# A change to a kernel

A Trainium2 kernel in raw Bass. Each change is traced through the code before it is run; then its result is given, and at the end why.

## The reference

~~~python
import numpy as np
import jax
import jax.numpy as jnp
def _softmax(x, axis=-1):
    return jax.nn.softmax(x, axis=axis)
def _gelu(x):
    return jax.nn.gelu(x, approximate=True)
def _silu(x):
    return jax.nn.silu(x)
def _sigmoid(x):
    return jax.nn.sigmoid(x)
def _layernorm(x, axis=-1, eps=1e-5):
    m = jnp.mean(x, axis=axis, keepdims=True)
    v = jnp.var(x, axis=axis, keepdims=True)
    return (x - m) / jnp.sqrt(v + eps)
def _scatter_add(tgt, idx, src, axis=0):
    return tgt.at[idx].add(src)
def _segment_sum(src, seg, n):
    return jax.ops.segment_sum(src, seg, n)
kernel_name = 'mk_adj_preln_d1_adj_256_335a5b'
def setup_inputs(seed: int = 0):
    np.random.seed(seed)
    _w = jnp.asarray
    def _rec_inputs():
        import jax
        import jax.numpy as jnp
        _gk = jax.random.key(seed)
        x = -0.000929 + 1 * jax.random.normal(jax.random.fold_in(_gk, 1), (8192, 256), jnp.float32)
        _a = jax.random.bernoulli(jax.random.fold_in(_gk, 2), 0.00390625, (8192, 8192))
        _a = jnp.logical_or(_a, jnp.eye(8192, dtype=bool))
        _af = _a.astype(jnp.float32)
        _af = _af * jax.random.uniform(jax.random.fold_in(_gk, 3), (8192, 8192), jnp.float32, 0.05, 1)
        adj = _af
        return x, adj
    x, adj = _rec_inputs()
    def _L0_gnn_setup():
        import jax, jax.numpy as jnp
        import numpy as np
        N = 4096
        IN = 256
        H = 8
        D = 32
        ALPHA = 0.2
        key = jax.random.key(seed)
        ks = jax.random.split(key, 9)
        xav = lambda k, sh: jax.random.normal(k, sh, jnp.float32) * np.float32(np.sqrt(2.0 / (sh[0] + sh[-1])))
        return {'x': jax.random.normal(ks[0], (N, IN), jnp.float32), 'adj_matrix': jax.random.uniform(ks[1], (N, N), jnp.float32), 'W': xav(ks[2], (H * D, IN)), 'We': xav(ks[3], (H, 1)), 'be': jnp.zeros((H,), jnp.float32), 'a_src': xav(ks[4], (H, D)), 'a_dst': xav(ks[5], (H, D)), 'Wr': xav(ks[6], (H * D, IN)), 'br': jnp.zeros((H * D,), jnp.float32)}
    _L0_gnn_all = _L0_gnn_setup()
    _L0_gnn_in = {k: v for k, v in _L0_gnn_all.items() if k in ('W', 'We', 'be', 'a_src', 'a_dst', 'Wr', 'br', )}
    del _L0_gnn_all
    return {
        "x": x,
        "adj": adj,
        "L0_gnn_W": _L0_gnn_in["W"],
        "L0_gnn_We": _L0_gnn_in["We"],
        "L0_gnn_be": _L0_gnn_in["be"],
        "L0_gnn_a_src": _L0_gnn_in["a_src"],
        "L0_gnn_a_dst": _L0_gnn_in["a_dst"],
        "L0_gnn_Wr": _L0_gnn_in["Wr"],
        "L0_gnn_br": _L0_gnn_in["br"],
    }
def reference(x, adj, L0_gnn_W, L0_gnn_We, L0_gnn_be, L0_gnn_a_src, L0_gnn_a_dst, L0_gnn_Wr, L0_gnn_br):
    import jax
    import jax.numpy as jnp
    def _L0_gnn_ref(x, adj_matrix, W, We, be, a_src, a_dst, Wr, br):
        import jax, jax.numpy as jnp
        import numpy as np
        N = 4096
        IN = 256
        H = 8
        D = 32
        ALPHA = 0.2
        n = x.shape[0]
        h = (x @ W.T).reshape(n, H, D)
        s_src = jnp.einsum('nhd,hd->nh', h, a_src)
        s_dst = jnp.einsum('nhd,hd->nh', h, a_dst)
        attn = s_src[:, None, :] + s_dst[None, :, :]
        attn = attn + adj_matrix[:, :, None] * We[:, 0] + be
        mask = (adj_matrix > 0)[:, :, None]
        attn = jnp.where(mask, attn, -jnp.inf)
        attn = jax.nn.leaky_relu(attn, ALPHA)
        attn = jax.nn.softmax(attn, axis=1)
        h_out = jnp.einsum('ijh,jhd->ihd', attn, h).reshape(n, H * D)
        return h_out + x @ Wr.T + br
    h = jnp.maximum(_layernorm(x, axis=-1), 0.0)
    x = x + _L0_gnn_ref(h, adj, L0_gnn_W, L0_gnn_We, L0_gnn_be, L0_gnn_a_src, L0_gnn_a_dst, L0_gnn_Wr, L0_gnn_br)
    return x
_drawn_inputs = setup_inputs
def setup_inputs(seed=0):
    import zlib
    import numpy as np
    out = dict(_drawn_inputs(seed))
    spreads = {'L0_gnn_be': (0.0, 0.8), 'L0_gnn_br': (0.0, 0.1)}
    factors = {'L0_gnn_We': 3.947, 'L0_gnn_a_src': 2.776}
    for name, (base, spread) in spreads.items():
        noise = np.random.default_rng([zlib.crc32(name.encode()), seed]).standard_normal(out[name].shape)
        drawn = base * np.exp(spread * noise) if base else spread * noise
        out[name] = jnp.asarray(drawn.astype(out[name].dtype))
    for name, factor in factors.items():
        out[name] = (out[name] * factor).astype(out[name].dtype)
    return out
~~~

## The kernel

This version passes the check below. Parts that the changes do not touch are left out, as marked.

~~~python
import concourse.bass as bass
from concourse import mybir
from contextlib import ExitStack
F32 = mybir.dt.float32
BF16 = mybir.dt.bfloat16
U32 = mybir.dt.uint32
I32 = mybir.dt.int32
ALU = mybir.AluOpType
ACT = mybir.ActivationFunctionType
AX = mybir.AxisListType
P = 128
ALPHA = 0.2
EPS = 1e-5
SEG = 256
SLOTS = 64
SHORT = 48
MID = 56
FIRM = 40
GS = 16
NG = SLOTS // GS
NS = SHORT // GS
SHARE = 12
ROWS = 2 * SHORT + SLOTS - SHORT
CODE = 8192
PAD = -3.0e38
FLOOR = -5.0e37
CHUNK = 64
MAIN, SLOW = 0, 1
def build(nc, x, adj, W, We, be, a_src, a_dst, Wr, br, out):
    N, IN = x.shape
    H, D = a_src.shape
    E = D + 1
    C = H * E
    CS = C + H
    T = N // P
    NSEG = N // SEG
    KC = IN // P
    HC = H // KC
    XQ = 4
    CNT = 512
    NCNT = N // CNT
    NCH = N // CHUNK
    h_rows = nc.dram_tensor("h_rows", (N, C), F32, kind="Internal").ap()
    ht_rows = nc.dram_tensor("ht_rows", (N, IN), F32, kind="Internal").ap()
    ctx = ExitStack()
    with ctx:
        def sb(name, shape, dt=F32):
            return ctx.enter_context(nc.sbuf_tensor(name, shape, dt))
        def ps(name, shape):
            return ctx.enter_context(nc.psum_tensor(name, shape, F32))
        def sem(name):
            return ctx.enter_context(nc.semaphore(name))
        ident = sb("ident", [P, P])
        ones = sb("ones", [1, P])
        br_row = sb("br_row", [1, IN])
# ... lines 56 to 61 left out
        used = [T * IN]
        def before(*shape):
            n = 1
            for k in shape:
                n *= k
            used[0] += n
            flat = gath[:, used[0] - n:used[0]]
            return flat.rearrange("p (a b) -> p a b", a=shape[0]) if len(shape) == 2 else flat
        w_nat, wr_nat = before(KC, IN), before(KC, IN)
        w_t = before(KC, CS)
        stats = before(T, 6)
        hn, h_t = before(2, IN), before(4, IN)
        h_row = before(4, C)
        mom, rstd, nmr = before(3, T), before(T), before(T)
        seg_i = before(NSEG, 8).bitcast(I32)
        be_row = before(H)
        adj_t = sb("adj_t", [P, 2, N])
        seg_base = sb("seg_base", [P, NSEG * 8])
        row_i = sb("row_i", [P, 1], I32)
        row_id = sb("row_id", [P, 1])
        top_v = sb("top_v", [P, NSEG * 8])
        top_j = sb("top_j", [P, NSEG * 8], U32)
        key_hi = sb("key_hi", [P, NSEG * 8], U32)
        key_lo = sb("key_lo", [P, NSEG * 8], U32)
        code = top_j
        col = key_lo[:, :].bitcast(F32)
        junk = key_hi[:, :].bitcast(F32)
        list_hi = sb("list_hi", [P, SLOTS], U32)
        list_lo = sb("list_lo", [P, SLOTS], U32)
        nb, vhi = key_hi[:, 0:SLOTS], key_hi[:, SLOTS:2 * SLOTS]
        own = key_lo[:, 0:SLOTS].bitcast(F32)
        pen = sb("pen", [P, 2, SLOTS])
        vlist = sb("vlist", [P, 2, SLOTS], U32)
        idx = sb("idx", [P, 2, SLOTS], U32)
        score0 = sb("score0", [P, 2, SLOTS * H])
        sgn = sb("sgn", [P, CNT], BF16)
# ... lines 98 to 110 left out
        gmax = sb("gmax", [P, H])
# ... lines 112 to 114 left out
        x_tile = sb("x_tile", [P, 2, IN])
        ht_in = sb("ht_in", [P, 2, IN])
        o_buf = sb("o_buf", [P, 2, IN])
# ... lines 118 to 120 left out
        p_b = [ps(f"p_b{i}", [P, IN]) for i in range(2)]
# ... lines 122 to 124 left out
        cells = gath[:, :].rearrange("p (a e) -> p a e", e=E)
        def row(b, s):
            return b * SHORT + s if s < SHORT else SHORT + s
# ... lines 128 to 135 left out
        norm_ok = sem("norm_ok")
        hn_ok = sem("hn_ok")
        tr_ok = sem("tr_ok")
        ht_ok = sem("ht_ok")
        mm_ok = sem("mm_ok")
        hrow_ok = sem("hrow_ok")
        h_st = [sem(f"h_st{i}") for i in range(2)]
        ht_st = [sem(f"ht_st{i}") for i in range(2)]
        base_ok = sem("base_ok")
        adj_in = [sem(f"adj_in{i}") for i in range(2)]
        segs_done = sem("segs_done")
        count_ok = sem("count_ok")
        kept_ok = sem("kept_ok")
# ... lines 149 to 151 left out
        rows_in = [[sem(f"rows_in{b}_{g}") for g in range(NG)] for b in range(2)]
        z_ok = sem("z_ok")
        p_ok = sem("p_ok")
        w_ok = sem("w_ok")
        sum_ok = sem("sum_ok")
# ... lines 157 to 160 left out
        x_ld = [sem(f"x_ld{i}") for i in range(2)]
# ... lines 162 to 167 left out
        sl_x = sem("sl_x")
# ... lines 169 to 177 left out
        passed = {k: sem(f"passed_{k}") for k in ("sp", "pool", "act", "dve", "pe")}
        def wait_reg(eng, name, sm, value):
            eng.wait_ge(sm, value)
            eng.sem_inc(passed[name], 1)
        block = ctx.enter_context(nc.Block())
        @block.sync
        def _(sp):
# ... lines 185 to 194 left out
            sp.dma_start(adj_t[:, 0, :], adj[0:P, :]).then_inc(adj_in[0], 16)
            xt = x.rearrange("(t p) c -> p t c", p=P)
            for q in range(XQ):
                a, b = q * T // XQ, (q + 1) * T // XQ
                sp.dma_start(x_sb[:, a:b, :], xt[:, a:b, :]).then_inc(x_in[q], 16)
            sp.dma_start(adj_t[:, 1, :], adj[P:2 * P, :]).then_inc(adj_in[1], 16)
            with sp.Fori(0, T // 4) as i:
                for q in range(2):
                    pair = bass.ds((4 * i + 2 * q) * P, 2 * P)
                    wait_reg(sp, "sp", ht_ok, 4 * i + 2 * q + 4)
                    sp.dma_start(ht_rows[pair, :].rearrange("(k p) c -> p k c", p=P),
                                 h_t[:, 2 * q:2 * q + 2, :]).then_inc(ht_st[q], 16)
                    wait_reg(sp, "sp", hrow_ok, 4 * i + 2 * q + 4)
                    sp.dma_start(h_rows[pair, :].rearrange("(k p) c -> p k c", p=P),
                                 h_row[:, 2 * q:2 * q + 2, :]).then_inc(h_st[q], 16)
            for q in range(2):
                sp.wait_ge(ht_st[q], 16 * (T // 4) + 16)
            def load_x(t, b):
                wait_reg(sp, "sp", o_ok, t + 1)
                sp.dma_start(x_tile[:, b, :], x[bass.ds(t * P, P), :]).then_inc(x_ld[b], 16)
                sp.dma_start(ht_in[:, b, :], ht_rows[bass.ds(t * P, P), :]).then_inc(ht_ld[b], 16)
            def load_adj(t, b):
                wait_reg(sp, "sp", segs_done, t + 1)
                wait_reg(sp, "sp", count_ok, t + 1)
                sp.dma_start(adj_t[:, b, :], adj[bass.ds((t + 2) * P, P), :]).then_inc(adj_in[b], 16)
            def store_o(t, b):
                wait_reg(sp, "sp", o_ok, t + 3)
                sp.dma_start(out[bass.ds(t * P, P), :], o_buf[:, b, :]).then_inc(o_st[b], 16)
            load_x(0, 0)
            load_adj(0, 0)
# ... lines 225 to 240 left out
            with sp.If(flagged > 0):
                with sp.Fori(0, T) as t:
                    flag = sp.value_load(todo[0:1, t, 0:1], min_val=0, max_val=1)
                    nth = sp.value_load(todo[0:1, t, 1:2], min_val=0, max_val=T)
                    with sp.If(flag > 0):
                        wait_reg(sp, "sp", sl_free, nth * NCH + 1)
                        sp.dma_start(x_tile[:, 0, :], x[bass.ds(t * P, P), :]).then_inc(sl_x, 16)
                        sp.dma_start(ht_in[:, 0, :], ht_rows[bass.ds(t * P, P), :]).then_inc(sl_ht, 16)
                        with sp.Fori(0, NCH) as i:
                            wait_reg(sp, "sp", sl_free, nth * NCH + i + 1)
                            sp.dma_start(slots[:, 0:CHUNK, :],
                                         h_rows[bass.ds(i * CHUNK, CHUNK), :].partition_broadcast(P)).then_inc(sl_h, 16)
                            sp.dma_start(v_in, adj[bass.ds(t * P, P), bass.ds(i * CHUNK, CHUNK)]).then_inc(sl_v, 16)
                        wait_reg(sp, "sp", sl_o, nth + 1)
                        sp.dma_start(out[bass.ds(t * P, P), :], o_buf[:, 0, :]).then_inc(sl_st, 16)
                        wait_reg(sp, "sp", sl_st, 16 * nth + 32)
        @block.gpsimd
        def _(pool):
            nc.gpsimd.memset(ident[:, :], 0.0).then_inc(base_ok, 1)
            nc.gpsimd.memset(ones[:, :], 1.0).then_inc(consts, 1)
            nc.gpsimd.iota(seg_i[:, :, :], [[SEG, NSEG], [0, 8]], base=CODE, channel_multiplier=0).then_inc(base_ok, 1)
            nc.gpsimd.iota(row_i[:, :], [[0, 1]], base=0, channel_multiplier=1).then_inc(base_ok, 1)
            pool.wait_ge(base_ok, 3)
            nc.gpsimd.affine_select(out=ident[:, :], in_=ident[:, :], compare_op=ALU.not_equal, fill=1.0,
                                    base=0, pattern=[[-1, P]], channel_multiplier=1).then_inc(consts, 1)
            nc.gpsimd.memset(gath[:, used[0]:ROWS * C], 0.0).then_inc(consts, 1)
            for b in range(2):
                pool.wait_ge(h_st[b], 16 * (T // 4) + 16)
                pool.wait_ge(ht_st[b], 16 * (T // 4) + 16)
            def gather(b, s):
                pool.indirect_dma_start(slots[:, row(b, s), :], None, h_rows[:, :],
                                        bass.IndirectOffsetOnAxis(ap=idx[:, b, s:s + 1], axis=0)
                                        ).then_inc(rows_in[b][s // GS], 16)
            def gather_tile(t, b):
                wait_reg(pool, "pool", list_ok, t + 1)
                longest = pool.value_load(plan[0:1, b, 0:1], min_val=0, max_val=SLOTS)
                for s in range(SLOTS):
                    if s < FIRM:
                        if s % GS == 0:
                            wait_reg(pool, "pool", sum_ok, NG * t + s // GS + 1)
                        gather(b, s)
                    else:
                        with pool.If(longest > s):
                            if s % GS == 0:
                                wait_reg(pool, "pool", sum_ok, NG * t + 2 * NG)
                            gather(b, s)
            with pool.Fori(0, T // 2) as i:
# ... lines 288 to 290 left out
        def _(act):
            def count(t, b, loads):
                wait_reg(act, "act", adj_in[b], loads)
                wait_reg(act, "act", kept_ok, t + 1)
                for q in range(NCNT):
                    act.drain()
                    nc.scalar.activation(sgn[:, :], adj_t[:, b, q * CNT:(q + 1) * CNT], ACT.Relu)
                    act.drain()
                    last = nc.scalar.activation(sgn[:, :], sgn[:, :], ACT.Sign,
                                                accum_out=npos[:, b, q:q + 1])
                last.then_inc(count_ok, 1)
# ... lines 302 to 305 left out
            def norm(t, b):
                wait_reg(act, "act", tr_ok, t + 1)
                nc.scalar.activation(hn[:, b, :], x_sb[:, t, :], ACT.Relu, scale=rstd[:, bass.ds(t, 1)],
                                     bias=nmr[:, bass.ds(t, 1)]).then_inc(hn_ok, 1)
            def evacuate(t, b, i):
                wait_reg(act, "act", mm_ok, t + 3)
                if b % 2 == 0:
                    wait_reg(act, "act", h_st[b // 2], 16 * i + 16)
                nc.scalar.activation(s_src[:, t, :], p_a[b % 2][:, C:CS], ACT.Copy)
                nc.scalar.activation(h_row[:, b, :], p_a[b % 2][:, 0:C], ACT.Copy).then_inc(hrow_ok, 1)
# ... lines 316 to 325 left out
            def score_edges(t, b):
                wait_reg(act, "act", v_ok, t + 1)
                s0 = score0[:, b, :].rearrange("p (s h) -> p s h", h=H)
                for h in range(H):
                    last = nc.scalar.activation(s0[:, :, h], vlist[:, b, :].bitcast(F32), ACT.Identity,
                                                scale=we_row[:, h:h + 1], bias=s_src[:, t, h:h + 1])
                last.then_inc(score0_ok, 1)
            def exps(t, b):
                wait_reg(act, "act", z_ok, t + 1)
                wait_reg(act, "act", sum_ok, NG * t + 2 * NG)
                nc.scalar.activation(cells[:, b * SHORT * H:(b + 1) * SHORT * H, D], z[:, 0:SHORT * H], ACT.Exp)
                nc.scalar.activation(cells[:, 2 * SHORT * H:, D], z[:, SHORT * H:], ACT.Exp).then_inc(p_ok, 1)
                act.drain()
                for a in range(row(b, SHORT - SHARE) * H, row(b, SHORT - 1) * H + H):
                    last = nc.scalar.activation(cells[:, a, 0:D], cells[:, a, 0:D], ACT.Copy, scale=cells[:, a, D:E])
                last.then_inc(a_ok, 1)
            act.wait_ge(src_ok, 1)
            act.wait_ge(consts, 3)
# ... lines 344 to 355 left out
            with act.If(flagged > 0):
                with act.Fori(0, T) as t:
                    flag = act.value_load(todo[0:1, t, 0:1], min_val=0, max_val=1)
                    nth = act.value_load(todo[0:1, t, 1:2], min_val=0, max_val=T)
                    with act.If(flag > 0):
                        with act.Fori(0, NCH) as i:
                            wait_reg(act, "act", sl_z, nth * NCH + i + 1)
                            nc.scalar.activation(cells[:, 0:CHUNK * H, D], score0[:, 0, :], ACT.Exp)
                            nc.scalar.activation(corr[:, :], dmax[:, :], ACT.Exp).then_inc(sl_p, 1)
        @block.tensor
        def _(pe):
            def turn(t):
                wait_reg(pe, "pe", kept_ok, t + 3)
                nc.tensor.transpose(p_st[0:1, 0:P], kept[:, 0:1], ident[:, :])
                nc.tensor.transpose(p_st[0:1, P:2 * P], kept[:, 1:2], ident[:, :]).then_inc(worst_tr, 1)
            pe.wait_ge(consts, 2)
            pe.wait_ge(w_in, 16 * (5 + 2 * KC))
            n = 0
            for nat in (w_nat, wr_nat):
                for c in range(KC):
                    for k in range(KC):
                        if n >= 2:
                            pe.wait_ge(wtr_used, n - 1)
                        nc.tensor.transpose(p_tr[n % 2][:, 0:P], nat[:, c, k * P:(k + 1) * P],
                                            ident[:, :]).then_inc(wtr_ok, 1)
                        n += 1
            pe.wait_ge(diag_ok, 1)
# ... lines 383 to 389 left out
            def tr(t, b):
                wait_reg(pe, "pe", hn_ok, t + 1)
                wait_reg(pe, "pe", ht_ok, t + 1)
                for k in range(KC):
                    last = nc.tensor.transpose(p_tr[b][:, k * P:(k + 1) * P], hn[:, b, k * P:(k + 1) * P], ident[:, :])
                last.then_inc(tr_ok, 1)
            def project(t, b):
                wait_reg(pe, "pe", ht_ok, t + 3)
                wait_reg(pe, "pe", hrow_ok, t + 1)
                for k in range(KC):
                    last = nc.tensor.matmul(p_a[b % 2][:, :], h_t[:, b, k * P:(k + 1) * P], w_t[:, k, :],
                                            start=(k == 0), stop=(k == KC - 1))
                last.then_inc(mm_ok, 1)
# ... lines 403 to 411 left out
            def part(t, b, g, stop, n, size=GS):
                wait_reg(pe, "pe", w_ok, NG * t + g + 1)
                if g == NS - 1:
                    wait_reg(pe, "pe", a_ok, t + 1)
                for s in range(g * GS, g * GS + size):
                    last = nc.tensor.matmul(p_a[b][:, 0:C], ident[:, :], slots[:, row(b, s), :],
                                            start=(s == 0), stop=(stop and s == g * GS + size - 1))
                last.then_inc(sum_ok, n)
            def residual(b):
                for k in range(KC):
                    nc.tensor.matmul(p_b[b][:, :], ht_in[:, b, k * P:(k + 1) * P], wr_t[:, k, :],
                                     start=(k == 0), stop=False)
                return nc.tensor.matmul(p_b[b][:, :], ones[0:1, :], br_row[0:1, :], start=False, stop=True)
            def sums(t, b, i):
                wait_reg(pe, "pe", list_ok, t + 1)
                longest = pe.value_load(plan[0:1, b, 0:1], min_val=0, max_val=SLOTS)
                wait_reg(pe, "pe", o_ok, t + 1)
                wait_reg(pe, "pe", ht_ld[b], 16 * i + 16)
                residual(b)
                for g in range(NS - 1):
                    part(t, b, g, False, 1)
                with pe.If(longest > SHORT):
                    part(t, b, NS - 1, False, 1)
                    with pe.If(longest > MID):
                        part(t, b, NS, True, 1)
                    with pe.Else():
                        part(t, b, NS, True, 1, MID - SHORT)
                with pe.Else():
                    part(t, b, NS - 1, True, 1 + NG - NS)
            with pe.Fori(0, T // 2 - 1) as i:
                for b in range(2):
# ... lines 443 to 448 left out
            flagged = pe.value_load(total[0:1, 0:1], min_val=0, max_val=T)
            with pe.If(flagged > 0):
                with pe.Fori(0, T) as t:
                    flag = pe.value_load(todo[0:1, t, 0:1], min_val=0, max_val=1)
                    nth = pe.value_load(todo[0:1, t, 1:2], min_val=0, max_val=T)
                    with pe.If(flag > 0):
                        wait_reg(pe, "pe", sl_ht, 16 * nth + 16)
                        residual(0).then_inc(sl_res, 1)
                        with pe.Fori(0, NCH) as i:
                            wait_reg(pe, "pe", sl_p, nth * NCH + i + 1)
                            wait_reg(pe, "pe", sl_w, nth * NCH + i + 1)
                            for s in range(CHUNK):
                                last = nc.tensor.matmul(p_a[0][:, 0:C], ident[:, :], slots[:, s, :],
                                                        start=(s == 0), stop=(s == CHUNK - 1))
                            last.then_inc(sl_sum, 1)
        @block.vector
        def _(v):
            V = nc.vector
            def bc(ap, shape, axis):
                return ap.unsqueeze(axis).broadcast_to(shape)
            for sm, n in ((tr_ok, 2), (ht_ok, 2), (mm_ok, 2), (hrow_ok, 2), (kept_ok, 2),
                          (o_ok, 2), (sum_ok, 2 * NG), (sl_free, 1), (sl_st, 16),
                          *((st, 16) for st in (*h_st, *ht_st, *o_st))):
                v.sem_inc(sm, n)
            V.memset(a_diag[:, :, :], 0.0)
            V.memset(cum[:, :, :], 0.0)
            V.memset(z[:, :], 0.0)
            V.memset(ords[:, :], 0.0)
            v.wait_ge(w_in, 16 * (5 + 2 * KC))
            v.drain()
            for n in range(2):
                for c in range(KC):
                    for q in range(HC):
                        r = slice(q * D, (q + 1) * D)
# ... lines 483 to 496 left out
                        n += 1
            for k in range(KC):
                v.wait_ge(wtr_ok, n + k + 1)
                V.tensor_copy(w_t[:, k, C:CS], p_b[k][:, 0:H])
                V.tensor_copy(heads[:, k, :, D], p_b[k][:, H:2 * H]).then_inc(wtr_used, 1)
            v.wait_ge(base_ok, 3)
            V.tensor_copy(seg_base[:, :], seg_i[:, :, :].rearrange("p n k -> p (n k)"))
            V.tensor_copy(row_id[:, :], row_i[:, :])
            def f(ap):
                return ap.bitcast(F32)
            def pack(t, b, loads):
                wait_reg(v, "dve", adj_in[b], loads)
                for n in range(NSEG):
                    V.max(top_v[:, 8 * n:8 * n + 8], adj_t[:, b, n * SEG:(n + 1) * SEG])
                v.drain()
                for n in range(NSEG):
                    last = V.max_index(top_j[:, 8 * n:8 * n + 8], top_v[:, 8 * n:8 * n + 8],
                                       adj_t[:, b, n * SEG:(n + 1) * SEG])
                last.then_inc(segs_done, 1)
                v.drain()
                V.tensor_tensor(col, top_j[:, :], seg_base[:, :], ALU.add)
                V.tensor_scalar(junk, top_v[:, :], 0.0, 0.0, ALU.is_gt, ALU.add, accum_out=kept[:, 0:1])
                V.tensor_scalar(top_v[:, :], top_v[:, :], 0.0, None, ALU.max)
                v.drain()
                V.scalar_tensor_tensor(code[:, :], top_v[:, :], 0.0, col, ALU.is_gt, ALU.mult)
                v.drain()
                V.tensor_scalar(key_hi[:, :], code[:, :], 16, None, ALU.logical_shift_left)
                v.drain()
                bits = top_v[:, :].bitcast(U32)
                V.scalar_tensor_tensor(key_lo[:, :], bits, 0xFFFF, key_hi[:, :], ALU.bitwise_and, ALU.bitwise_or)
                v.drain()
                V.scalar_tensor_tensor(key_hi[:, :], bits, 16, key_hi[:, :], ALU.logical_shift_right, ALU.bitwise_or)
                v.drain()
                def largest(r, extra=()):
                    s = slice(8 * r, 8 * r + 8)
                    for lst, key in ((list_hi, key_hi), (list_lo, key_lo)):
                        V.max(f(lst[:, s]), f(key[:, :]))
                    for step in extra:
                        step()
                def strike(r, extra=()):
                    s = slice(8 * r, 8 * r + 8)
                    for lst, key in ((list_hi, key_hi), (list_lo, key_lo)):
                        V.match_replace(f(key[:, :]), f(lst[:, s]), f(key[:, :]), 0.0)
                    for step in extra:
                        step()
                def rank(r, between=(), after=()):
                    largest(r, between)
                    v.drain()
                    strike(r, after)
                    v.drain()
                def counted_row():
                    wait_reg(v, "dve", count_ok, t + 1)
                    V.tensor_reduce(kept[:, 1:2], npos[:, b, :], axis=AX.X, op=ALU.add)
                def lost():
                    V.tensor_tensor(kept[:, 1:2], kept[:, 1:2], kept[:, 0:1], ALU.not_equal)
                def flag_row():
                    V.scalar_tensor_tensor(kept[:, 1:2], kept[:, 0:1], float(SLOTS), kept[:, 1:2],
                                           ALU.is_gt, ALU.max).then_inc(kept_ok, 1)
                def longest_row():
                    wait_reg(v, "dve", worst_tr, t + 1)
                    V.tensor_reduce(worst[:, :], p_st[0:1, :].rearrange("p (a q) -> p a q", q=P), axis=AX.X, op=ALU.max)
                def flag_tile():
                    V.tensor_copy(flags[0:1, bass.ds(t, 1)], worst[:, 1:2])
                    V.tensor_scalar(cut[:, 0:1], worst[:, 0:1], float(SLOTS), None, ALU.min)
                def parts_over():
                    for n, g in enumerate((NS - 1, NS)):
                        V.tensor_scalar(cut[:, n + 1:n + 2], cut[:, 0:1], float(-GS * g),
                                        FIRM % GS if n == 0 else 0.0, ALU.add, ALU.max)
                def parts_count():
                    V.tensor_scalar(cut[:, 1:], cut[:, 1:], float(GS), 16.0, ALU.min, ALU.mult)
                def counted():
                    V.tensor_tensor(cum[:, b, 1:], cum[:, b, 1:], cut[:, 1:], ALU.add)
                    V.tensor_copy(cum[:, b, 0:1], cut[:, 0:1])
                def make_plan():
                    V.tensor_copy(plan[:, b, :], cum[:, b, :]).then_inc(plan_self, 1)
# ... lines 572 to 578 left out
                largest(last)
                wait_reg(v, "dve", plan_self, t + 1)
                longest = v.value_load(plan[0:1, b, 0:1], min_val=0, max_val=SLOTS)
                v.drain()
                with v.If(longest > SHORT):
# ... lines 584 to 591 left out
                    with v.Else():
                        V.memset(list_hi[:, MID:], 0)
                        V.memset(list_lo[:, MID:], 0)
                with v.Else():
                    V.memset(list_hi[:, SHORT:], 0)
                    V.memset(list_lo[:, SHORT:], 0)
                v.drain()
                V.tensor_scalar(vhi, list_hi[:, :], 0xFFFF, 16, ALU.bitwise_and, ALU.logical_shift_left)
                V.tensor_scalar(nb, list_hi[:, :], 16, CODE - 1, ALU.logical_shift_right, ALU.bitwise_and)
                V.tensor_scalar(own, f(list_hi[:, :]), 0.0, row_id[:, 0:1], ALU.is_equal, ALU.mult)
                V.tensor_scalar(pen[:, b, :], f(list_hi[:, :]), 0.0, PAD, ALU.is_equal, ALU.mult)
                v.drain()
                V.scalar_tensor_tensor(vlist[:, b, :], list_lo[:, :], 0xFFFF, vhi,
                                       ALU.bitwise_and, ALU.bitwise_or).then_inc(v_ok, 1)
                V.tensor_tensor(idx[:, b, :], nb, own, ALU.add).then_inc(list_ok, 1)
                V.tensor_scalar(row_id[:, :], row_id[:, :], float(P), None, ALU.add)
            v.drain()
            pack(0, 0, 16)
            for q in range(XQ):
                v.wait_ge(x_in[q], 16)
                with v.Fori(q * T // XQ, (q + 1) * T // XQ) as t:
                    V.bn_stats(stats[:, t, :], x_sb[:, t, :])
            v.drain()
            V.tensor_tensor(mom[:, 0, :], stats[:, :, 1], stats[:, :, 4], ALU.add)
            V.tensor_tensor(mom[:, 1, :], stats[:, :, 2], stats[:, :, 5], ALU.add)
            V.tensor_tensor(mom[:, 2, :], stats[:, :, 1], stats[:, :, 4], ALU.subtract)
            v.drain()
            V.tensor_tensor(mom[:, 2, :], mom[:, 2, :], mom[:, 2, :], ALU.mult)
            V.tensor_scalar(mom[:, 0, :], mom[:, 0, :], 0.5, None, ALU.mult)
            V.tensor_scalar(mom[:, 1, :], mom[:, 1, :], 1.0 / IN, EPS, ALU.mult, ALU.add)
            v.drain()
            V.scalar_tensor_tensor(mom[:, 1, :], mom[:, 2, :], 0.25, mom[:, 1, :], ALU.mult, ALU.add).then_inc(var_ok, 1)
            v.wait_ge(std_ok, 1)
            V.reciprocal(rstd[:, :], rstd[:, :])
            v.drain()
            V.scalar_tensor_tensor(nmr[:, :], mom[:, 0, :], -1.0, rstd[:, :], ALU.mult, ALU.mult).then_inc(norm_ok, 1)
            with v.Fori(0, T // 4) as i:
                for b in range(4):
                    wait_reg(v, "dve", tr_ok, 4 * i + b + 3)
                    if b % 2 == 0:
                        wait_reg(v, "dve", ht_st[b // 2], 16 * i + 16)
                    V.tensor_copy(h_t[:, b, :], p_tr[b % 2][:, :]).then_inc(ht_ok, 1)
            def score(t, b, n):
                zz = z[:, 0:n * H]
                z3 = zz.rearrange("p (s h) -> p s h", h=H)
                for s0, s1 in ((0, SHORT), (SHORT, n))[:1 + (n > SHORT)]:
                    V.tensor_tensor(z[:, s0 * H:s1 * H], score0[:, b, s0 * H:s1 * H],
                                    cells[:, row(b, s0) * H:row(b, s1 - 1) * H + H, D], ALU.add)
                v.drain()
                V.tensor_tensor(z3, z3, bc(pen[:, b, 0:n], [P, n, H], 2), ALU.add)
                v.drain()
                V.scalar_tensor_tensor(zz, zz, ALPHA, zz, ALU.mult, ALU.max)
                v.drain()
                V.tensor_reduce(gmax[:, :], zz.rearrange("p (s h) -> p h s", h=H), axis=AX.X, op=ALU.max)
                v.drain()
                V.tensor_scalar(gmax[:, :], gmax[:, :], FLOOR, None, ALU.max)
                v.drain()
                V.tensor_tensor(z3, z3, bc(gmax[:, :], [P, n, H], 1), ALU.subtract).then_inc(z_ok, 1)
            def weigh(b, g, n=GS, parts=1):
                a = slice(row(b, g * GS) * H, row(b, g * GS) * H + n * H)
                V.tensor_tensor(cells[:, a, 0:D], cells[:, a, 0:D],
                                cells[:, a, D:E].broadcast_to([P, n * H, D]), ALU.mult).then_inc(w_ok, parts)
            def planned(b):
                return [v.value_load(plan[0:1, b, n:n + 1], min_val=lo, max_val=hi) for n, lo, hi in
                        ((0, 0, SLOTS), (1, 16, 16 * GS * T), (2, 0, 16 * GS * T))]
            def attend(t, b, i, prev, regs):
                longest, upto_a, upto_b = regs
                wait_reg(v, "dve", score0_ok, t + 1)
                for g in range(NS - 1):
                    wait_reg(v, "dve", rows_in[b][g], (i + 1) * 16 * GS)
                wait_reg(v, "dve", rows_in[b][NS - 1], upto_a)
                with v.If(longest > SHORT):
                    wait_reg(v, "dve", rows_in[b][NS], upto_b)
                    with v.If(longest > MID):
                        score(t, b, SLOTS)
# ... lines 667 to 670 left out
                if prev is not None:
                    settle(*prev)
                wait_reg(v, "dve", p_ok, t + 1)
                for g in range(NS - 1):
                    weigh(b, g)
                with v.If(longest > SHORT):
                    weigh(b, NS - 1, GS - SHARE)
                    with v.If(longest > MID):
                        weigh(b, NS)
                    with v.Else():
                        weigh(b, NS, MID - SHORT)
                with v.Else():
                    weigh(b, NS - 1, GS - SHARE, 1 + NG - NS)
            def settle(t, b, i):
                wait_reg(v, "dve", sum_ok, NG * t + 3 * NG)
                wait_reg(v, "dve", x_ld[b], 16 * i + 16)
                wait_reg(v, "dve", o_st[b], 16 * i + 16)
                finish(b, p_a[b][:, 0:C], o_ok)
            def finish(b, sums, ready):
                a3 = sums.rearrange("p (h e) -> p h e", e=E)
                V.reciprocal(rden[:, :], a3[:, :, D])
                V.tensor_tensor(x_tile[:, b, :], x_tile[:, b, :], p_b[b][:, :], ALU.add)
                v.drain()
                V.tensor_tensor(o_buf[:, b, :].rearrange("p (h d) -> p h d", d=D), a3[:, :, 0:D],
                                bc(rden[:, :], [P, H, D], 2), ALU.mult)
                v.drain()
                V.tensor_tensor(o_buf[:, b, :], o_buf[:, b, :], x_tile[:, b, :], ALU.add).then_inc(ready, 1)
            v.wait_ge(hrow_ok, T + 2)
            V.tensor_tensor(s_src[:, :, :], s_src[:, :, :], bc(be_row[:, :], [P, T, H], 1), ALU.add).then_inc(src_ok, 1)
            v.wait_ge(consts, 3)
            regs = planned(0)
            pack(1, 1, 16)
            attend(0, 0, 0, None, regs)
            with v.Fori(0, T // 2 - 1) as i:
                regs = planned(1)
# ... lines 706 to 721 left out
            with v.If(flagged > 0):
                with v.Fori(0, T) as t:
                    flag = v.value_load(todo[0:1, t, 0:1], min_val=0, max_val=1)
                    nth = v.value_load(todo[0:1, t, 1:2], min_val=0, max_val=T)
                    with v.If(flag > 0):
                        V.memset(m[:, 0, :], FLOOR)
                        V.memset(acc, 0.0)
                        with v.Fori(0, NCH) as i:
# ... lines 730 to 732 left out
                            a3 = acc.rearrange("p (h e) -> p h e", e=E)
                            wait_reg(v, "dve", sl_v, 16 * n + 16)
                            V.tensor_tensor(s0, bc(v_in, s3, 2), bc(we_row[:, :], s3, 1), ALU.mult)
                            V.tensor_scalar(pen[:, 0, :], v_in, 0.0, PAD, ALU.is_le, ALU.mult)
                            v.drain()
                            V.tensor_tensor(s0, s0, s_src[:, bass.ds(t, 1), :].broadcast_to(s3), ALU.add)
                            wait_reg(v, "dve", sl_h, 16 * n + 16)
                            v.drain()
                            V.tensor_tensor(score0[:, 0, :], score0[:, 0, :], cells[:, 0:CHUNK * H, D], ALU.add)
# ... lines 742 to 752 left out
                            V.tensor_copy(m[:, 0, :], m[:, 1, :])
                            V.tensor_tensor(s0, s0, bc(m[:, 1, :], s3, 1), ALU.subtract).then_inc(sl_z, 1)
                            wait_reg(v, "dve", sl_p, n + 1)
                            V.tensor_tensor(cells[:, 0:CHUNK * H, 0:D], cells[:, 0:CHUNK * H, 0:D],
                                            cells[:, 0:CHUNK * H, D:E].broadcast_to([P, CHUNK * H, D]), ALU.mult).then_inc(sl_w, 1)
                            V.tensor_tensor(a3, a3, bc(corr[:, :], [P, H, E], 2), ALU.mult)
                            wait_reg(v, "dve", sl_sum, n + 1)
                            v.drain()
                            V.tensor_tensor(acc, acc, p_a[0][:, 0:C], ALU.add).then_inc(sl_free, 1)
                        v.drain()
                        wait_reg(v, "dve", sl_x, 16 * nth + 16)
                        wait_reg(v, "dve", sl_res, nth + 1)
                        wait_reg(v, "dve", sl_st, 16 * nth + 16)
                        finish(0, acc, sl_o)
                        v.drain()
_INS = ["x", "adj", "L0_gnn_W", "L0_gnn_We", "L0_gnn_be", "L0_gnn_a_src", "L0_gnn_a_dst", "L0_gnn_Wr", "L0_gnn_br"]
def kernel(**inputs):
# ... lines 770 to 772 left out
    from concourse.bass_utils import run_bass_kernel_spmd as _run
    nc = _bacc.Bacc("TRN2", target_bir_lowering=False, num_devices=1)
    arrays, args = {}, []
    for name in _INS:
        a = _np.ascontiguousarray(inputs[name])
        arrays[f"in_{name}_dram"] = a
        args.append(nc.dram_tensor(f"in_{name}_dram", a.shape, _mybir.dt.from_np(a.dtype), kind="ExternalInput").ap())
    args.append(nc.dram_tensor("out_0_dram", inputs["x"].shape, _mybir.dt.float32, kind="ExternalOutput").ap())
# ... lines 781 to 784 left out
~~~

## The check

Each version is built for the chip and then run in the instruction-level simulator with its race detector on. The run must end, and the outputs must be finite and agree with the reference within bounds. A version can fail by a data race, a semaphore race, a deadlock, NaN or inf, wrong values, a read of memory that it has not written, or a refusal by the build. The simulator fills memory that was never written with NaN and refuses most reads of bytes that still belong to an earlier tile. The race detector takes semaphore waits and drains, with what follows from them, as order. Queue order serves between TensorE's matmuls and transposes, except in the row-tile case below; on another engine it does not order a compute instruction's write after an earlier compute instruction's read, whatever the distance. It also counts as data races, when nothing orders them, two engines on one PSUM bank and 32-partition quadrant, reads included; two matmuls from different row tiles of one tiling mode into one bank and quadrant; and two Pool instructions in which different Q7 cores both read or both write the same 16 partitions, the cores being counted from each operand's start partition. A wait on an engine's compute instruction covers its earlier compute instructions. Most reads of SBUF or PSUM bytes last written under another tensor's name are refused, padding included.

## Change 1, to the kernel above

~~~diff
--- before.py
+++ after.py
@@ -22,8 +22,8 @@
 SHARE = 12
 ROWS = 2 * SHORT + SLOTS - SHORT
 CODE = 8192
-PAD = -3.0e38
-FLOOR = -5.0e37
+PAD = -1.5e38
+FLOOR = -2.5e37
 CHUNK = 64
 MAIN, SLOW = 0, 1
 def build(nc, x, adj, W, We, be, a_src, a_dst, Wr, br, out):
@@ -40,7 +40,7 @@
     CNT = 512
     NCNT = N // CNT
     NCH = N // CHUNK
-    h_rows = nc.dram_tensor("h_rows", (N, C), F32, kind="Internal").ap()
+    h_rows = nc.dram_tensor("h_rows", (N + P, C), F32, kind="Internal").ap()
     ht_rows = nc.dram_tensor("ht_rows", (N, IN), F32, kind="Internal").ap()
     ctx = ExitStack()
     with ctx:
@@ -73,10 +73,10 @@
         hn, h_t = before(2, IN), before(4, IN)
         h_row = before(4, C)
         mom, rstd, nmr = before(3, T), before(T), before(T)
-        seg_i = before(NSEG, 8).bitcast(I32)
+        seg_i = before(NSEG, 8).bitcast(U32)
         be_row = before(H)
         adj_t = sb("adj_t", [P, 2, N])
-        seg_base = sb("seg_base", [P, NSEG * 8])
+        seg_base = sb("seg_base", [P, NSEG * 8], U32)
         row_i = sb("row_i", [P, 1], I32)
         row_id = sb("row_id", [P, 1])
         top_v = sb("top_v", [P, NSEG * 8])
@@ -84,7 +84,6 @@
         key_hi = sb("key_hi", [P, NSEG * 8], U32)
         key_lo = sb("key_lo", [P, NSEG * 8], U32)
         code = top_j
-        col = key_lo[:, :].bitcast(F32)
         junk = key_hi[:, :].bitcast(F32)
         list_hi = sb("list_hi", [P, SLOTS], U32)
         list_lo = sb("list_lo", [P, SLOTS], U32)
@@ -139,6 +138,8 @@
         ht_ok = sem("ht_ok")
         mm_ok = sem("mm_ok")
         hrow_ok = sem("hrow_ok")
+        pad_ok = sem("pad_ok")
+        pad_st = sem("pad_st")
         h_st = [sem(f"h_st{i}") for i in range(2)]
         ht_st = [sem(f"ht_st{i}") for i in range(2)]
         base_ok = sem("base_ok")
@@ -198,6 +199,8 @@
                 a, b = q * T // XQ, (q + 1) * T // XQ
                 sp.dma_start(x_sb[:, a:b, :], xt[:, a:b, :]).then_inc(x_in[q], 16)
             sp.dma_start(adj_t[:, 1, :], adj[P:2 * P, :]).then_inc(adj_in[1], 16)
+            sp.wait_ge(pad_ok, 1)
+            sp.dma_start(h_rows[N:N + P, :], z[:, 0:C]).then_inc(pad_st, 16)
             with sp.Fori(0, T // 4) as i:
                 for q in range(2):
                     pair = bass.ds((4 * i + 2 * q) * P, 2 * P)
@@ -259,11 +262,12 @@
             nc.gpsimd.memset(ident[:, :], 0.0).then_inc(base_ok, 1)
             nc.gpsimd.memset(ones[:, :], 1.0).then_inc(consts, 1)
             nc.gpsimd.iota(seg_i[:, :, :], [[SEG, NSEG], [0, 8]], base=CODE, channel_multiplier=0).then_inc(base_ok, 1)
-            nc.gpsimd.iota(row_i[:, :], [[0, 1]], base=0, channel_multiplier=1).then_inc(base_ok, 1)
+            nc.gpsimd.iota(row_i[:, :], [[0, 1]], base=N, channel_multiplier=1).then_inc(base_ok, 1)
             pool.wait_ge(base_ok, 3)
             nc.gpsimd.affine_select(out=ident[:, :], in_=ident[:, :], compare_op=ALU.not_equal, fill=1.0,
                                     base=0, pattern=[[-1, P]], channel_multiplier=1).then_inc(consts, 1)
             nc.gpsimd.memset(gath[:, used[0]:ROWS * C], 0.0).then_inc(consts, 1)
+            pool.wait_ge(pad_st, 16)
             for b in range(2):
                 pool.wait_ge(h_st[b], 16 * (T // 4) + 16)
                 pool.wait_ge(ht_st[b], 16 * (T // 4) + 16)
@@ -333,8 +337,8 @@
             def exps(t, b):
                 wait_reg(act, "act", z_ok, t + 1)
                 wait_reg(act, "act", sum_ok, NG * t + 2 * NG)
-                nc.scalar.activation(cells[:, b * SHORT * H:(b + 1) * SHORT * H, D], z[:, 0:SHORT * H], ACT.Exp)
-                nc.scalar.activation(cells[:, 2 * SHORT * H:, D], z[:, SHORT * H:], ACT.Exp).then_inc(p_ok, 1)
+                nc.scalar.activation(cells[:, b * SHORT * H:(b + 1) * SHORT * H, D], z[:, 0:SHORT * H], ACT.Exp, scale=-1.0)
+                nc.scalar.activation(cells[:, 2 * SHORT * H:, D], z[:, SHORT * H:], ACT.Exp, scale=-1.0).then_inc(p_ok, 1)
                 act.drain()
                 for a in range(row(b, SHORT - SHARE) * H, row(b, SHORT - 1) * H + H):
                     last = nc.scalar.activation(cells[:, a, 0:D], cells[:, a, 0:D], ACT.Copy, scale=cells[:, a, D:E])
@@ -418,14 +422,16 @@
                                             start=(s == 0), stop=(stop and s == g * GS + size - 1))
                 last.then_inc(sum_ok, n)
             def residual(b):
+                nc.tensor.matmul(p_b[b][:, :], ident[:, :], x_tile[:, b, :], start=True, stop=False)
                 for k in range(KC):
                     nc.tensor.matmul(p_b[b][:, :], ht_in[:, b, k * P:(k + 1) * P], wr_t[:, k, :],
-                                     start=(k == 0), stop=False)
+                                     start=False, stop=False)
                 return nc.tensor.matmul(p_b[b][:, :], ones[0:1, :], br_row[0:1, :], start=False, stop=True)
             def sums(t, b, i):
                 wait_reg(pe, "pe", list_ok, t + 1)
                 longest = pe.value_load(plan[0:1, b, 0:1], min_val=0, max_val=SLOTS)
                 wait_reg(pe, "pe", o_ok, t + 1)
+                wait_reg(pe, "pe", x_ld[b], 16 * i + 16)
                 wait_reg(pe, "pe", ht_ld[b], 16 * i + 16)
                 residual(b)
                 for g in range(NS - 1):
@@ -452,6 +458,7 @@
                     flag = pe.value_load(todo[0:1, t, 0:1], min_val=0, max_val=1)
                     nth = pe.value_load(todo[0:1, t, 1:2], min_val=0, max_val=T)
                     with pe.If(flag > 0):
+                        wait_reg(pe, "pe", sl_x, 16 * nth + 16)
                         wait_reg(pe, "pe", sl_ht, 16 * nth + 16)
                         residual(0).then_inc(sl_res, 1)
                         with pe.Fori(0, NCH) as i:
@@ -473,6 +480,8 @@
             V.memset(a_diag[:, :, :], 0.0)
             V.memset(cum[:, :, :], 0.0)
             V.memset(z[:, :], 0.0)
+            v.drain()
+            V.memset(z[:, 0:C].rearrange("p (h e) -> p h e", e=E)[:, :, D], PAD).then_inc(pad_ok, 1)
             V.memset(ords[:, :], 0.0)
             v.wait_ge(w_in, 16 * (5 + 2 * KC))
             v.drain()
@@ -500,7 +509,7 @@
                 V.tensor_copy(w_t[:, k, C:CS], p_b[k][:, 0:H])
                 V.tensor_copy(heads[:, k, :, D], p_b[k][:, H:2 * H]).then_inc(wtr_used, 1)
             v.wait_ge(base_ok, 3)
-            V.tensor_copy(seg_base[:, :], seg_i[:, :, :].rearrange("p n k -> p (n k)"))
+            V.tensor_scalar(seg_base[:, :], seg_i[:, :, :].rearrange("p n k -> p (n k)"), 16, None, ALU.logical_shift_left)
             V.tensor_copy(row_id[:, :], row_i[:, :])
             def f(ap):
                 return ap.bitcast(F32)
@@ -514,18 +523,15 @@
                                        adj_t[:, b, n * SEG:(n + 1) * SEG])
                 last.then_inc(segs_done, 1)
                 v.drain()
-                V.tensor_tensor(col, top_j[:, :], seg_base[:, :], ALU.add)
+                V.scalar_tensor_tensor(code[:, :], top_j[:, :], 16, seg_base[:, :], ALU.logical_shift_left, ALU.bitwise_or)
                 V.tensor_scalar(junk, top_v[:, :], 0.0, 0.0, ALU.is_gt, ALU.add, accum_out=kept[:, 0:1])
                 V.tensor_scalar(top_v[:, :], top_v[:, :], 0.0, None, ALU.max)
                 v.drain()
-                V.scalar_tensor_tensor(code[:, :], top_v[:, :], 0.0, col, ALU.is_gt, ALU.mult)
-                v.drain()
-                V.tensor_scalar(key_hi[:, :], code[:, :], 16, None, ALU.logical_shift_left)
+                V.scalar_tensor_tensor(f(code[:, :]), top_v[:, :], 0.0, f(code[:, :]), ALU.is_gt, ALU.mult)
                 v.drain()
                 bits = top_v[:, :].bitcast(U32)
-                V.scalar_tensor_tensor(key_lo[:, :], bits, 0xFFFF, key_hi[:, :], ALU.bitwise_and, ALU.bitwise_or)
-                v.drain()
-                V.scalar_tensor_tensor(key_hi[:, :], bits, 16, key_hi[:, :], ALU.logical_shift_right, ALU.bitwise_or)
+                V.scalar_tensor_tensor(key_lo[:, :], bits, 0xFFFF, code[:, :], ALU.bitwise_and, ALU.bitwise_or)
+                V.scalar_tensor_tensor(key_hi[:, :], bits, 16, code[:, :], ALU.logical_shift_right, ALU.bitwise_or)
                 v.drain()
                 def largest(r, extra=()):
                     s = slice(8 * r, 8 * r + 8)
@@ -599,12 +605,11 @@
                 V.tensor_scalar(vhi, list_hi[:, :], 0xFFFF, 16, ALU.bitwise_and, ALU.logical_shift_left)
                 V.tensor_scalar(nb, list_hi[:, :], 16, CODE - 1, ALU.logical_shift_right, ALU.bitwise_and)
                 V.tensor_scalar(own, f(list_hi[:, :]), 0.0, row_id[:, 0:1], ALU.is_equal, ALU.mult)
-                V.tensor_scalar(pen[:, b, :], f(list_hi[:, :]), 0.0, PAD, ALU.is_equal, ALU.mult)
+                V.tensor_scalar(pen[:, b, FIRM:], f(list_hi[:, FIRM:]), 0.0, PAD, ALU.is_equal, ALU.mult)
                 v.drain()
                 V.scalar_tensor_tensor(vlist[:, b, :], list_lo[:, :], 0xFFFF, vhi,
                                        ALU.bitwise_and, ALU.bitwise_or).then_inc(v_ok, 1)
                 V.tensor_tensor(idx[:, b, :], nb, own, ALU.add).then_inc(list_ok, 1)
-                V.tensor_scalar(row_id[:, :], row_id[:, :], float(P), None, ALU.add)
             v.drain()
             pack(0, 0, 16)
             for q in range(XQ):
@@ -638,15 +643,13 @@
                     V.tensor_tensor(z[:, s0 * H:s1 * H], score0[:, b, s0 * H:s1 * H],
                                     cells[:, row(b, s0) * H:row(b, s1 - 1) * H + H, D], ALU.add)
                 v.drain()
-                V.tensor_tensor(z3, z3, bc(pen[:, b, 0:n], [P, n, H], 2), ALU.add)
+                V.tensor_tensor(z3[:, FIRM:, :], z3[:, FIRM:, :], bc(pen[:, b, FIRM:n], [P, n - FIRM, H], 2), ALU.add)
                 v.drain()
                 V.scalar_tensor_tensor(zz, zz, ALPHA, zz, ALU.mult, ALU.max)
                 v.drain()
                 V.tensor_reduce(gmax[:, :], zz.rearrange("p (s h) -> p h s", h=H), axis=AX.X, op=ALU.max)
                 v.drain()
-                V.tensor_scalar(gmax[:, :], gmax[:, :], FLOOR, None, ALU.max)
-                v.drain()
-                V.tensor_tensor(z3, z3, bc(gmax[:, :], [P, n, H], 1), ALU.subtract).then_inc(z_ok, 1)
+                V.scalar_tensor_tensor(z3, bc(gmax[:, :], [P, n, H], 1), FLOOR, z3, ALU.max, ALU.subtract).then_inc(z_ok, 1)
             def weigh(b, g, n=GS, parts=1):
                 a = slice(row(b, g * GS) * H, row(b, g * GS) * H + n * H)
                 V.tensor_tensor(cells[:, a, 0:D], cells[:, a, 0:D],
@@ -683,18 +686,16 @@
                     weigh(b, NS - 1, GS - SHARE, 1 + NG - NS)
             def settle(t, b, i):
                 wait_reg(v, "dve", sum_ok, NG * t + 3 * NG)
-                wait_reg(v, "dve", x_ld[b], 16 * i + 16)
                 wait_reg(v, "dve", o_st[b], 16 * i + 16)
                 finish(b, p_a[b][:, 0:C], o_ok)
             def finish(b, sums, ready):
                 a3 = sums.rearrange("p (h e) -> p h e", e=E)
                 V.reciprocal(rden[:, :], a3[:, :, D])
-                V.tensor_tensor(x_tile[:, b, :], x_tile[:, b, :], p_b[b][:, :], ALU.add)
                 v.drain()
                 V.tensor_tensor(o_buf[:, b, :].rearrange("p (h d) -> p h d", d=D), a3[:, :, 0:D],
                                 bc(rden[:, :], [P, H, D], 2), ALU.mult)
                 v.drain()
-                V.tensor_tensor(o_buf[:, b, :], o_buf[:, b, :], x_tile[:, b, :], ALU.add).then_inc(ready, 1)
+                V.tensor_tensor(o_buf[:, b, :], o_buf[:, b, :], p_b[b][:, :], ALU.add).then_inc(ready, 1)
             v.wait_ge(hrow_ok, T + 2)
             V.tensor_tensor(s_src[:, :, :], s_src[:, :, :], bc(be_row[:, :], [P, T, H], 1), ALU.add).then_inc(src_ok, 1)
             v.wait_ge(consts, 3)
@@ -760,7 +761,6 @@
                             v.drain()
                             V.tensor_tensor(acc, acc, p_a[0][:, 0:C], ALU.add).then_inc(sl_free, 1)
                         v.drain()
-                        wait_reg(v, "dve", sl_x, 16 * nth + 16)
                         wait_reg(v, "dve", sl_res, nth + 1)
                         wait_reg(v, "dve", sl_st, 16 * nth + 16)
                         finish(0, acc, sl_o)
~~~

### Trace

1. Hunks in order.
   - PAD and FLOOR are halved. `h_rows` grows to N+P = 8320 rows.
   - `seg_i` becomes a U32 view and `seg_base` a U32 tensor. `col` (on `key_lo`) is dropped.
   - Semaphores `pad_ok` and `pad_st` are added. SP stores `z[:, 0:C]` into rows 8192..8319.
   - `row_i` starts at N. Pool waits for `pad_st`.
   - `exps` uses `scale=-1.0`.
   - `residual` adds an ident × `x_tile` matmul into `p_b[b]`, with `x_ld` and `sl_x` waits moved to PE.
   - DVE writes PAD into `z`. `seg_base` is shifted. `pack` builds `code` already shifted, with two drains fewer.
   - `pen` covers only slots 40 and up, and the `row_id` increment goes.
   - `score` fuses floor and subtract with the sign reversed.
   - `finish` adds `p_b` directly, and its x waits go.

2. Pad row producer. DVE runs `V.memset(z[:, :], 0.0)`, `v.drain()`, then the strided memset with `.then_inc(pad_ok, 1)`. With C = 8·33 = 264, the positions are 32, 65, ..., 263, the D column of each head. `z` must hold 64·8 = 512 columns for `exps` to write 16 slots from `z[:, SHORT*H:]`, so 264 fit. The drain orders the two memsets, and `sp.wait_ge(pad_ok, 1)` covers both. Could SP block there? DVE reaches the memset before its first wait, so no cycle forms.

3. Pad row consumer. Pool waits `pad_st` ≥ 16 before any gather, and one DMA supplies exactly 16. Could DVE overwrite `z` while that DMA reads it? The first `score` follows waits on `rows_in`, whose gathers follow Pool's `pad_st` wait. The chain DMA → Pool → gather → DVE closes it.

4. Indices. A pad slot has `list_hi` = 0, so `nb` = 0 and `own` = 1·`row_id` = 8192+p; the sum is at most 8319, inside 8320 rows. A real slot has `own` = 0 and `nb` = column. `row_id` must now be constant across tiles, and the increment is indeed gone. All rows 0..8191 are written by the pair stores, as before.

5. Key bits. `seg_i` runs from 8192 to 8192+31·256 = 16128. Shifted by 16 that is 0x20000000 to 0x3F000000. `top_j` is 0..255, so OR equals add: code = (8192+column)<<16, at most 0x3FFF0000. Is `f(code)` times the comparison exact? These patterns are normal positive floats, and times 1.0 keeps every bit; times 0.0 gives zero. The Trainium skill's page on DVE scalar operands says bit-vector ops pass raw bits, so the shift and OR are exact. The resulting `key_hi` and `key_lo` equal the earlier ones.

6. Drains in `pack`. `code` is written, drained, rewritten as float, drained, then read twice. The drain that went stood between a read and a write of `key_hi`; now both key instructions read `code` and `bits` and write different tensors. `junk` (on `key_hi`) was written two drains earlier. `seg_base` is written before the `v.drain()` ahead of `pack(0, 0, 16)`. `top_v` keeps its order: the comparison read, then the in-place max, untouched by the diff. Part of `pack` is left out and is not relied on.

7. Magnitudes. Slots below 40 are always gathered (`if s < FIRM`). A pad there gives z = about −1.5e38, and after `ALPHA` with max −3e37. Slots 40 and up: gathered pads give PAD+PAD = −3e38, below the fp32 limit of 3.4e38, then −6e37. Ungathered ones hold a finite stale D value plus PAD, so −3e37.
   Each row has its diagonal edge with adjacency ≥ 0.05, so `gmax` is ordinary. The last op gives max(gmax, FLOOR) − z, zero or more, and `scale=-1.0` restores z − gmax. Pads come to exp(−3e37) = 0. Even a head with no real score would give FLOOR + 3e37 = 5e36, still zero.

8. Stale D values. Can an ungathered slot hold PAD in D and escape `pen`? `exps` overwrites all D cells each tile, for 48 slots of b and the 16 shared ones, leaving values in [0, 1]. Before the first tile, the `gath` bytes are early data or zeros, as they were for ungathered slots earlier; `pen` masks 40 to n. Slots from n on are neither weighed nor summed. `z` beyond column 384 starts at 0, giving exp 1, and later holds non-negative differences; nothing overflows.

9. Weighted pads. The row has zeros in 0..31, and 0·0 = 0, on DVE and in the ACT share alike. The denominator gains 0.

10. `score` shapes. For n = 48, `z3[:, 40:, :]` is [P, 8, 8] against `pen[:, b, 40:48]` broadcast; for 56 and 64 it is 16 and 24 slots. `pen` is written for exactly 40..63 and the add reads nothing below. The slow path writes all of `pen[:, 0, :]` itself. In the fused op `gmax` is drained before it is read, and `z3` is read and written in place element by element.

11. `residual`. ident.T @ `x_tile` is [128, 256] fp32, 1 KiB, within one bank. `start=True` sits on the first matmul only and the rest accumulate, as the PSUM rules of the Trainium skill ask. Who orders the x DMA? PE waits `x_ld[b]` ≥ 16i+16, the same trip count as `ht_ld[b]`, and both DMAs are issued by `load_x`.
    Reuse: the load for t+2 waits `o_ok` ≥ t+3, which comes after `finish(t)`, after `sum_ok` for t, after the residual matmuls on PE. No DVE access to `x_tile` remains. At t = 0, `o_ok` is preset to 2, so the load and PE both proceed.

12. `finish`. `rden` is drained before use. `o_buf` is drained before the final add, which has one PSUM input, `p_b`. PE writes `p_b[b]` again only after `o_ok` t+1, posted by that last read. Reading `p_b` later in the sequence therefore stays inside the guarded window.

13. Slow path. PE waits `sl_x` 16·nth+16; `finish` waits `sl_res`, which follows the residual. The next x load follows SP's `sl_st` wait, hence `sl_o`, hence that PE read. Its exp keeps s0 − m with no sign change, and both lines there are untouched, so it is consistent. With the new constants, −3e37 + 2.5e37 = −5e36 gives 0.

14. Weighing. No fault was found in ordering, masks or key arithmetic. The riskiest new access is the DMA reading `z` as the pad row, closed by `pool.wait_ge(pad_st, 16)` ahead of every gather; next is PE's read of `x_tile`, closed by its `x_ld` wait. What remains open is whether the builder takes the U32 iota. The forecast is a pass.

Verdict before the run: it passes the check (chance of passing: 86 in 100).

### Result

The version passed the check.

## Why change 1 passed

A near version produced NaN or inf:

~~~text
NonfiniteError: z has 5720 nonfinite elements, 11.637369791666668%
~~~

From that version to this one:

~~~diff
--- before.py
+++ after.py
@@ -23,6 +23,6 @@
 ROWS = 2 * SHORT + SLOTS - SHORT
 CODE = 8192
-PAD = -3.0e38
-FLOOR = -5.0e37
+PAD = -1.5e38
+FLOOR = -2.5e37
 CHUNK = 64
 MAIN, SLOW = 0, 1
~~~

The fragile place is a padding slot at index 40 or above that is really gathered. Its D cell holds PAD, copied from the padding row that `V.memset(z[:, 0:C]...[:, :, D], PAD)` made, and `score` then adds `pen`, which is PAD again on slots from `FIRM` on. The penalty is still needed there, because `pool.If(longest > s)` may skip the gather and leave a stale finite D.

So PAD can be counted twice. With `PAD = -1.5e38` the sum is about -3e38, inside fp32's roughly 3.4e38. After `ALPHA` it is -6e37, and subtracting from a row maximum leaves a finite difference whose negated exp is 0. `FLOOR = -2.5e37` stays above 0.2·PAD = -3e37, so a head with only padding still gives zero weight.

The near version differs only in these constants. There -3e38 twice is -6e38, which overflows to -inf in `z`, the tensor named by the message. The count fits: 5720 of 128·384 = 49152 elements is 11.637 %, and 5720 = 8·715, that is 715 padding cells times 8 heads; likely those in slots 40 to 47 of a tile with n = 48.

The deciding rule is fp32 range applied to the code's own sum; the refusal of a non-finite value comes from the message. The chip was not run.

The trace in hindsight. Step 7 decided it: it formed PAD+PAD = -3e38 and compared it with 3.4e38, the bound that the near version breaks. Step 6 is false in "The drain that went stood between a read and a write of `key_hi`": two drains went, and the other, as the diff marks it, stood between the comparison that wrote `code` and the shift into `key_hi` that read it. Both new key instructions read `code`, behind a kept drain, so its conclusion holds. Step 2's width of 512 for `z` was inferred, since its declaration is left out; step 10's 56-slot case and step 13's slow-path leaky step also rest on left-out lines. The pass settles the open doubt over the U32 iota for the build.

To carry over. When a mask constant moves into gathered data while an additive penalty with the same constant stays on some slots, add both for a slot that gets each and compare the sum with the fp32 limit, then check that the floor still lies above the scaled constant.
